# FFN phase: PSUM layout of the gate/up product and of the quantiser's per-block maxima and inverses

A Trainium2 kernel in raw Bass, reviewed for correctness before it was run.

## The reference

~~~python
import numpy as np
import jax
import jax.numpy as jnp
def _softmax(x, axis=-1):
    return jax.nn.softmax(x, axis=axis)
def _gelu(x):
    return jax.nn.gelu(x, approximate=True)
def _silu(x):
    return jax.nn.silu(x)
def _sigmoid(x):
    return jax.nn.sigmoid(x)
def _layernorm(x, axis=-1, eps=1e-05):
    m = jnp.mean(x, axis=axis, keepdims=True)
    v = jnp.var(x, axis=axis, keepdims=True)
    return (x - m) / jnp.sqrt(v + eps)
def _scatter_add(tgt, idx, src, axis=0):
    return tgt.at[idx].add(src)
def _segment_sum(src, seg, n):
    return jax.ops.segment_sum(src, seg, n)
kernel_name = 'mk_macaron_d1_jaxref_r4_230e6f'
def setup_inputs(seed: int=0):
    np.random.seed(seed)
    _w = jnp.asarray
    def _L0_attn_setup():
        import jax, jax.numpy as jnp
        import numpy as np
        B, S, D, H = (2, 256, 256, 16)
        DK = D // H
        DE = D // 8
        SCALE = 1.0 / float(np.sqrt(DK))
        def _reference_tuple_inner(X, Wq, Wk, Wv, Wo, We):
            b, s, d = X.shape
            h, dk = (H, d // H)
            ctx = X @ We.T
            influence = jnp.einsum('bqe,bke->bqk', ctx, ctx)
            def heads(W):
                return (X @ W.T).reshape(b, s, h, dk).transpose(0, 2, 1, 3)
            Q, K, V = (heads(Wq), heads(Wk), heads(Wv))
            scores = jnp.einsum('bhqd,bhkd->bhqk', Q, K) * SCALE + 0.1 * influence[:, None]
            attn = jax.nn.softmax(scores, axis=-1)
            out = jnp.einsum('bhqk,bhkd->bhqd', attn, V)
            out = out.transpose(0, 2, 1, 3).reshape(b, s, d) @ Wo.T
            return (out, attn)
        key = jax.random.key(seed)
        ks = jax.random.split(key, 6)
        p = lambda k, shape: jax.random.normal(k, shape, dtype=jnp.float32) * 0.02
        return {'X': jax.random.normal(ks[0], (B, S, D), dtype=jnp.float32), 'Wq': p(ks[1], (D, D)), 'Wk': p(ks[2], (D, D)), 'Wv': p(ks[3], (D, D)), 'Wo': p(ks[4], (D, D)), 'We': p(ks[5], (DE, D))}
    _L0_attn_in = _L0_attn_setup()
    def _L0_ffn_setup():
        import jax, jax.numpy as jnp
        import numpy as np
        BLOCK = 16
        _GRID = jnp.array([0.0, 0.5, 1.0, 1.5, 2.0, 3.0, 4.0, 6.0], dtype=jnp.float32)
        _MID = jnp.array([0.25, 0.75, 1.25, 1.75, 2.5, 3.5, 5.0], dtype=jnp.float32)
        def fp4_quant_dequant(x):
            shape = x.shape
            xb = x.reshape(shape[:-1] + (shape[-1] // BLOCK, BLOCK))
            scale = jnp.max(jnp.abs(xb), axis=-1, keepdims=True) / 6.0
            scale = jnp.maximum(scale, jnp.float32(1e-12))
            xn = xb / scale
            idx = jnp.searchsorted(_MID, jnp.abs(xn))
            q = _GRID[idx] * jnp.sign(xn) * scale
            return q.reshape(shape)
        def fp4_linear(x, w):
            xq = fp4_quant_dequant(x)
            wq = fp4_quant_dequant(w)
            return jnp.einsum('bsk,nk->bsn', xq, wq)
        key = jax.random.key(seed)
        k1, k2, k3, k4 = jax.random.split(key, 4)
        H, I = (256, 704)
        x = jax.random.normal(k1, (4, 1024, H), dtype=jnp.float32)
        w_gate = jax.random.normal(k2, (I, H), dtype=jnp.float32) * 0.02
        w_up = jax.random.normal(k3, (I, H), dtype=jnp.float32) * 0.02
        w_down = jax.random.normal(k4, (H, I), dtype=jnp.float32) * 0.02
        return {'x': x, 'w_gate': w_gate, 'w_up': w_up, 'w_down': w_down}
    _L0_ffn_in = _L0_ffn_setup()
    _d = {'L0_attn_X': _L0_attn_in['X'], 'L0_attn_Wq': _L0_attn_in['Wq'], 'L0_attn_Wk': _L0_attn_in['Wk'], 'L0_attn_Wv': _L0_attn_in['Wv'], 'L0_attn_Wo': _L0_attn_in['Wo'], 'L0_attn_We': _L0_attn_in['We'], 'L0_ffn_w_gate': _L0_ffn_in['w_gate'], 'L0_ffn_w_up': _L0_ffn_in['w_up'], 'L0_ffn_w_down': _L0_ffn_in['w_down']}
    _x0 = _d['L0_attn_X']
    _d['L0_attn_X'] = jax.random.normal(jax.random.fold_in(jax.random.key(seed), 1), (1, 4096, 256), dtype=_x0.dtype)
    del _x0
    return _d
def reference(L0_attn_X, L0_attn_Wq, L0_attn_Wk, L0_attn_Wv, L0_attn_Wo, L0_attn_We, L0_ffn_w_gate, L0_ffn_w_up, L0_ffn_w_down):
    def _L0_attn_ref(X, Wq, Wk, Wv, Wo, We):
        import jax, jax.numpy as jnp
        import numpy as np
        B, S, D, H = (2, 256, 256, 16)
        DK = D // H
        DE = D // 8
        SCALE = 1.0 / float(np.sqrt(DK))
        def _reference_tuple_inner(X, Wq, Wk, Wv, Wo, We):
            b, s, d = X.shape
            h, dk = (H, d // H)
            ctx = X @ We.T
            influence = jnp.einsum('bqe,bke->bqk', ctx, ctx)
            def heads(W):
                return (X @ W.T).reshape(b, s, h, dk).transpose(0, 2, 1, 3)
            Q, K, V = (heads(Wq), heads(Wk), heads(Wv))
            scores = jnp.einsum('bhqd,bhkd->bhqk', Q, K) * SCALE + 0.1 * influence[:, None]
            attn = jax.nn.softmax(scores, axis=-1)
            out = jnp.einsum('bhqk,bhkd->bhqd', attn, V)
            out = out.transpose(0, 2, 1, 3).reshape(b, s, d) @ Wo.T
            return (out, attn)
        return _reference_tuple_inner(X, Wq, Wk, Wv, Wo, We)[0]
    def _L0_ffn_ref(x, w_gate, w_up, w_down):
        import jax, jax.numpy as jnp
        import numpy as np
        BLOCK = 16
        _GRID = jnp.array([0.0, 0.5, 1.0, 1.5, 2.0, 3.0, 4.0, 6.0], dtype=jnp.float32)
        _MID = jnp.array([0.25, 0.75, 1.25, 1.75, 2.5, 3.5, 5.0], dtype=jnp.float32)
        def fp4_quant_dequant(x):
            shape = x.shape
            xb = x.reshape(shape[:-1] + (shape[-1] // BLOCK, BLOCK))
            scale = jnp.max(jnp.abs(xb), axis=-1, keepdims=True) / 6.0
            scale = jnp.maximum(scale, jnp.float32(1e-12))
            xn = xb / scale
            idx = jnp.searchsorted(_MID, jnp.abs(xn))
            q = _GRID[idx] * jnp.sign(xn) * scale
            return q.reshape(shape)
        def fp4_linear(x, w):
            xq = fp4_quant_dequant(x)
            wq = fp4_quant_dequant(w)
            return jnp.einsum('bsk,nk->bsn', xq, wq)
        gate = fp4_linear(x, w_gate)
        y = fp4_linear(x, w_up)
        h = jax.nn.silu(gate) * y
        return fp4_linear(h, w_down)
    x = L0_attn_X
    x = x + 0.5 * _L0_ffn_ref(_layernorm(x, axis=-1), L0_ffn_w_gate, L0_ffn_w_up, L0_ffn_w_down)
    x = x + _L0_attn_ref(_layernorm(x, axis=-1), L0_attn_Wq, L0_attn_Wk, L0_attn_Wv, L0_attn_Wo, L0_attn_We)
    x = x + 0.5 * _L0_ffn_ref(_layernorm(x, axis=-1), L0_ffn_w_gate, L0_ffn_w_up, L0_ffn_w_down)
    return x
_drawn_inputs = setup_inputs
def setup_inputs(seed=0):
    import zlib
    import numpy as np
    out = dict(_drawn_inputs(seed))
    spreads = {}
    factors = {'L0_attn_Wq': 8.0,
     'L0_attn_Wk': 8.0,
     'L0_attn_Wv': 8.0,
     'L0_attn_Wo': 8.0,
     'L0_attn_We': 8.0}
    for name, (base, spread) in spreads.items():
        noise = np.random.default_rng([zlib.crc32(name.encode()), seed]).standard_normal(out[name].shape)
        drawn = base * np.exp(spread * noise) if base else spread * noise
        out[name] = jnp.asarray(drawn.astype(out[name].dtype))
    for name, factor in factors.items():
        out[name] = (out[name] * factor).astype(out[name].dtype)
    return out
~~~

## The kernel before

This version failed with a data race:

~~~text
PsumBankConflict: PSUM bank conflict (core 0): PE WRITE(y_ps_1) and the earlier DVE WRITE(y_ps_1) both use PSUM bank 7, partitions 0-31, and nothing orders them: the earlier instruction is DVE instruction #126 and engine PE is only synchronized with DVE instructions through #125. Two engines may not access one 2048-byte PSUM bank within the same 32-partition quadrant at the same time, reads included and whether or not their bytes overlap (here partitions 0-127 on DVE and 0-127 on PE): the bank is one single-ported RAM per partition and the hardware does not arbitrate. On trn2 the NEFF runs to completion and NRT reports TRAINIUM_NC_ERROR_TYPE_PSUM_COLLISION (NRT_EXEC_COMPLETED_WITH_ERR, code 1004), a colliding read can return corrupted data and a colliding Activation or DVE write is mostly dropped; measured for every pairing of a PE write, an Activation read or write and a DVE read or write in one block, clean across quadrants and across banks. Order the two with a semaphore wait, or put them on different banks. (neuron-cc's scheduler fences such pairs, in a pass concourse does not run; Tile serializes the accesses to each PSUM bank.)
Prior Instruction I-636 : DVE TensorReduce wait:S[h_ready_1]>=4 out=[dt.float32@y_ps_1_set+376:[[512, 128], [1, 60]]] in=[dt.float32@src1_1_set:[[960, 128], [16, 60], [1, 16]]] op=AluOpType.max axis=AxisListType.X apply_absolute_value=True  update:S[joint_chain_1]++1
[cut]
~~~

Parts that the change does not touch are left out, as marked.

~~~python
from contextlib import ExitStack, contextmanager
import numpy as np
import concourse.bass as bass
from concourse import mybir
F32 = mybir.dt.float32
F32R = mybir.dt.float32r
I32 = mybir.dt.int32
ALU = mybir.AluOpType
ACT = mybir.ActivationFunctionType
AX = mybir.AxisListType
P = 128
T = 4096
TT = T // P
D = 256
KD = D // P
H = 16
DK = D // H
DE = D // 8
I = 704
HI = I // 2
IP = 768
KI = IP // P
BLK = 16
QB = 512
NQB = T // QB
KT = T // P
QT = QB // P
KB = T // 512
STEPS = H * NQB
EPS = 1e-5
SCALE = DK ** -0.5
ABOVE = 1.0 - 2.0 ** -22
# ... lines 33 to 71 left out
class Quant:
    def __init__(self, src, nb, small, xn, step):
        self.src, self.nb, self.xn, self.step = src, nb, xn, step
        self.amax, self.scale, self.inv = small[:, 0, :], small[:, 1, :], small[:, 2, :]
QUANT_STEPS = 6
def quant_front(dve, quants):
    for q, chain in quants:
        chain.settle()
        chain.step(dve.tensor_reduce(q.amax, blocks_of(q.src), AX.X, ALU.max, apply_absolute_value=True))
    for q, chain in quants:
        chain.settle()
        chain.step(dve.tensor_scalar(q.scale, q.amax, 1.0 / 6.0, 1e-12, ALU.mult, ALU.max))
    for q, chain in quants:
        chain.settle()
        chain.step(dve.reciprocal(q.inv, q.scale))
    for q, chain in quants:
        chain.settle()
        chain.step(dve.tensor_scalar(q.inv, q.inv, ABOVE, None, ALU.mult))
    for q, chain in quants:
        chain.settle()
        chain.step(dve.tensor_tensor(blocks_of(q.xn), blocks_of(q.src), spread(q.inv, q.nb), ALU.mult))
    for q, chain in quants:
        chain.settle()
        chain.step(dve.tensor_scalar(q.step.bitcast(I32), q.xn.bitcast(I32), 0x7F800000, None, ALU.bitwise_and))
    last = []
    for q, chain in quants:
        chain.settle()
        last.append(dve.tensor_scalar(q.step, q.step, 1.0, 1.5 * 2.0 ** 22, ALU.max, ALU.mult))
    return last
def quant_back(pool, chain, q, dst, free=None):
    chain(pool.tensor_tensor(q.xn, q.xn, q.step, ALU.add))
    chain(pool.tensor_tensor(q.xn, q.xn, q.step, ALU.subtract))
    if free is not None:
        pool.wait_ge(*free)
    return pool.tensor_tensor(blocks_of(dst), blocks_of(q.xn), spread(q.scale, q.nb), ALU.mult)
def three_products(pe, out, w_hi, w_lo, m_hi, m_lo, start, stop):
    pe.matmul(out, w_hi, m_hi, start=start, stop=False)
    pe.matmul(out, w_hi, m_lo, start=False, stop=False)
    return pe.matmul(out, w_lo, m_hi, start=False, stop=stop)
def weights_phase(nc, sem, weights, ident, sel, x_all, x_in, stats, out_w, dram, w_saved):
    wg, wu, wd, wq, wk, wv, wo, we = weights
    with ExitStack() as ctx:
        sb = lambda name, shape, dt=F32: ctx.enter_context(nc.sbuf_tensor(name, shape, dt))
        RP = 88
        RT = I // RP
# ... lines 117 to 127 left out
        ps = [ctx.enter_context(nc.psum_tensor(f"w_ps{n}", [P, 2, 512], F32)) for n in range(4)]
        X_LOADS = 4
# ... lines 130 to 133 left out
        units = []
        for m, (hi, lo, at) in enumerate([(out_w["gu_hi"], out_w["gu_lo"], 0), (out_w["gu_hi"], out_w["gu_lo"], I)]):
            for k in range(KD):
                turns = [(raw[m][:, t * D + k * P:t * D + (k + 1) * P], RP, t // 4, (t % 4) * RP) for t in range(RT)]
                cols = slice(at, at + I)
                units.append((("ffn", m), turns, lambda q: q[:, 0:2, 0:HI],
                              hi[:, k, cols].rearrange("p (a b) -> p a b", a=2), lo[:, k, cols].rearrange("p (a b) -> p a b", a=2)))
        for k in range(0, KI, 4):
            n = min(4, KI - k)
# ... lines 143 to 155 left out
        with nc.Block() as block:
            @block.sync
            def _(sp):
# ... lines 159 to 165 left out
                for c in range(X_LOADS):
                    tiles = slice(c * TT // X_LOADS, (c + 1) * TT // X_LOADS)
                    sp.dma_start(x_all[:, tiles, :], xv[:, tiles, :]).then_inc(x_loaded[c], 16)
                sp.wait_ge(w_hi_ready, len(units))
# ... lines 170 to 210 left out
            def _(pe):
                pe.wait_ge(ident_ready, 3)
                for u, ((kind, m), turns, *_) in enumerate(units):
# ... lines 214 to 219 left out
                    if u >= 4:
                        pe.wait_ge(w_lo_ready, u - 3)
                    for src, rows, bank, col in turns:
                        last = pe.transpose(ps[u % 4][:, bank, col:col + rows], src, ident[0:rows, 0:rows])
                    last.then_inc(w_turned, 1)
            @block.scalar
# ... lines 226 to 229 left out
def norm_scales(dve, link, norm, var_ready, root_ready):
    stats, mean, var, tmp, rstd, root = norm
    me, mo = stats[:, :, 1], stats[:, :, 4]
    link(dve.tensor_tensor(mean, me, mo, ALU.add))
    link(dve.tensor_scalar(mean, mean, 0.5, None, ALU.mult))
    link(dve.tensor_tensor(tmp, me, mo, ALU.subtract))
    link(dve.tensor_tensor(tmp, tmp, tmp, ALU.mult))
    link(dve.tensor_tensor(var, stats[:, :, 2], stats[:, :, 5], ALU.add))
    link(dve.tensor_scalar(var, var, 1.0 / D, EPS, ALU.mult, ALU.add))
    dve.scalar_tensor_tensor(out=var, in0=tmp, scalar=0.25, in1=var, op0=ALU.mult, op1=ALU.add).then_inc(var_ready, 1)
    dve.wait_ge(var_ready, 1)
    dve.wait_ge(root_ready, 1)
    link(dve.reciprocal(rstd, root))
    link(dve.tensor_tensor(tmp, rstd, rstd, ALU.mult))
    link(dve.tensor_tensor(tmp, tmp, var, ALU.mult))
    link(dve.tensor_scalar(tmp, tmp, -0.5, 1.5, ALU.mult, ALU.add))
    return dve.tensor_tensor(rstd, rstd, tmp, ALU.mult)
MAGIC = 1.5 * 2.0 ** 22
JOINT_STEPS = 4
X_LEAD = 4
def ffn_phase(nc, sem, tag, x_all, norm, ident, reload, w, out, w_saved):
    stats, mean, var, tmp, rstd, root = norm
    with ExitStack() as ctx:
        sb = lambda name, shape, dt=F32: ctx.enter_context(nc.sbuf_tensor(name + tag, shape, dt))
        pb = lambda name, shape: ctx.enter_context(nc.psum_tensor(name + tag, shape, F32))
        sm = lambda name: sem(name + tag)
        J, JP = D + I, D + IP
        NX, NJ = D // BLK, (D + I) // BLK
        xc, sg = sb("xc", [P, D]), sb("sg", [P, I])
        src, xn, step, dst = [[sb(f"{name}{n}", [P, width]) for n in range(2)] for name, width in [("src", J), ("xn", J), ("step", J), ("dst", JP)]]
        scale = [sb(f"scale{n}", [P, NJ]) for n in range(2)]
        around = sb("around", [P, 2])
        xt_hi, xt_lo = sb("xt_hi", [P, KD, P], F32R), sb("xt_lo", [P, KD, P], F32R)
        ht_hi, ht_lo = sb("ht_hi", [P, KI, P], F32R), sb("ht_lo", [P, KI, P], F32R)
        g_ps = pb("g_ps", [P, 4, 512])
        ht_ps = pb("ht_ps", [P, 2, 512])
        xt_ps = pb("xt_ps", [P, 512])
        y_ps = pb("y_ps", [P, 512])
        amax, inv = [[y_ps[:, D + (2 * n + i) * NJ:D + (2 * n + i + 1) * NJ] for n in range(2)] for i in range(2)]
        ht_view = ht_ps[:, :, 0:3 * P]
        three = lambda a: a[:, :, :].rearrange("p (a b) c -> p a (b c)", a=2)
        stats_ready, var_ready, root_ready, rstd_ready = sm("stats_ready"), sm("var_ready"), sm("root_ready"), sm("rstd_ready")
        norm_chain, joint_chain, pool_chain, filled = sm("norm_chain"), sm("joint_chain"), sm("pool_chain"), sm("filled")
        centre_ready, xc_ready, xh_ready = sm("centre_ready"), sm("xc_ready"), sm("xh_ready")
        power_ready, above_ready, step_ready, q_ready = sm("power_ready"), sm("above_ready"), sm("step_ready"), sm("q_ready")
        xt_ready, xhi_ready, xlo_ready = sm("xt_ready"), sm("xhi_ready"), sm("xlo_ready")
        gu_ready, sg_ready, h_ready = sm("gu_ready"), sm("sg_ready"), sm("h_ready")
        ht_ready, hhi_ready, hlo_ready, dn_ready, x_done, stored = sm("ht_ready"), sm("hhi_ready"), sm("hlo_ready"), sm("dn_ready"), sm("x_done"), sm("stored")
        def blocks_at(t):
            return (0 if exists(t + X_LEAD) else NX), (NJ if exists(t) else NX)
        def run(eng, rounds, chains=()):
            first, last = 4, TT - 6
            for t in range(first):
                rounds(t, t % 2)
            with eng.Fori(first, last, 2) as t, ExitStack() as counts:
                for chain, per in chains:
                    counts.enter_context(chain.counting(t, first, last, per))
                for n in range(2):
                    rounds(t + n, n)
            for t in range(last, TT + 4):
                rounds(t, t % 2)
        with nc.Block() as block:
            @block.sync
            def _(sp):
                if out is not None:
                    ov = out.rearrange("a (t p) d -> (a t) p d", p=P)
# ... lines 296 to 303 left out
            def _(pool):
# ... lines 305 to 309 left out
                def joint_back(t, n):
                    lo, hi = blocks_at(t)
                    cols = slice(lo * BLK, hi * BLK)
                    pool.wait_ge(step_ready, t + X_LEAD + 1)
                    chain(pool.tensor_tensor(xn[n][:, cols], xn[n][:, cols], step[n][:, cols], ALU.add))
                    chain(pool.tensor_tensor(xn[n][:, cols], xn[n][:, cols], step[n][:, cols], ALU.subtract))
                    if exists(t + X_LEAD - 2):
                        pool.wait_ge(xt_ready, t + X_LEAD - 1)
                    if exists(t - 2):
                        pool.wait_ge(ht_ready, t - 1)
                    pool.tensor_tensor(blocks_of(dst[n][:, cols]), blocks_of(xn[n][:, cols]), spread(scale[n][:, lo:hi], hi - lo), ALU.mult).then_inc(q_ready, 1)
                def rounds(t, n):
                    if exists(t):
                        joint_back(t, n)
                for t in range(-X_LEAD, 0):
                    joint_back(t, t % 2)
                run(pool, rounds, [(chain, 2)])
            @block.vector
            def _(dve):
                norm_scales(dve, Chain(dve, norm_chain), norm, var_ready, root_ready).then_inc(rstd_ready, 1)
                dve.wait_ge(rstd_ready, 1)
                dve.tensor_scalar(tmp, mean, -1.0, None, ALU.mult).then_inc(centre_ready, 1)
                chain = Chain(dve, joint_chain)
                def x_lo(t):
                    dve.wait_ge(xhi_ready, t + 1)
                    if not is_first(t):
                        dve.wait_ge(gu_ready, t)
                    dve.tensor_tensor(xt_lo[:, :, :].rearrange("p a b -> p (a b)"), xt_ps[:, 0:D],
                                      xt_hi[:, :, :].rearrange("p a b -> p (a b)").bitcast(F32), ALU.subtract).then_inc(xlo_ready, 1)
                def hidden(t, n):
                    dve.wait_ge(sg_ready, t + 1)
                    dve.tensor_tensor(src[n][:, D:J].rearrange("p (a b) -> p a b", a=2), sg[:, :].rearrange("p (a b) -> p a b", a=2),
                                      g_ps[:, 2:4, 0:HI], ALU.mult).then_inc(h_ready, 1)
                def h_lo(t):
                    dve.wait_ge(hhi_ready, t + 1)
                    if not is_first(t):
                        dve.wait_ge(dn_ready, t)
                    dve.tensor_tensor(three(ht_lo), ht_view, three(ht_hi).bitcast(F32), ALU.subtract).then_inc(hlo_ready, 1)
                def residual(t):
                    dve.wait_ge(dn_ready, t + 1)
                    dve.scalar_tensor_tensor(out=x_all[:, t, :], in0=y_ps[:, 0:D], scalar=0.5, in1=x_all[:, t, :],
                                             op0=ALU.mult, op1=ALU.add).then_inc(x_done, 1)
                def statistics(t):
                    dve.wait_ge(x_done, t + 1)
                    dve.bn_stats(stats[:, t, :], x_all[:, t, :]).then_inc(stats_ready, 1)
                def joint_front(t, n):
                    lo, hi = blocks_at(t)
                    cols, small = slice(lo * BLK, hi * BLK), slice(lo, hi)
                    if exists(t + X_LEAD):
                        dve.wait_ge(xh_ready, t + X_LEAD + 1)
                    if exists(t):
                        dve.wait_ge(h_ready, t + 1)
                    chain(dve.tensor_reduce(amax[n][:, small], blocks_of(src[n][:, cols]), AX.X, ALU.max, apply_absolute_value=True))
                    if exists(t + X_LEAD - 2):
                        dve.wait_ge(q_ready, t + X_LEAD - 1)
                    chain(dve.tensor_scalar(scale[n][:, small], amax[n][:, small], 1.0 / 6.0, 1e-12, ALU.mult, ALU.max))
                    chain(dve.reciprocal(inv[n][:, small], scale[n][:, small]))
                    chain(dve.scalar_tensor_tensor(out=blocks_of(xn[n][:, cols]), in0=spread(inv[n][:, small], hi - lo), scalar=ABOVE,
                                                   in1=blocks_of(src[n][:, cols]), op0=ALU.mult, op1=ALU.mult))
                    dve.tensor_scalar(step[n][:, cols].bitcast(I32), xn[n][:, cols].bitcast(I32), 0x7F800000, None, ALU.bitwise_and).then_inc(power_ready, 1)
                def rounds(t, n):
                    if exists(t):
# ... lines 372 to 389 left out
            def _(act):
                act.wait_ge(var_ready, 1)
                act.activation(root, var, ACT.Sqrt).then_inc(root_ready, 1)
                def x_norm(t, n):
                    if not is_first(t):
                        act.wait_ge(xh_ready, t)
                    act.activation(xc[:, :], x_all[:, t, :], ACT.Identity, bias=tmp[:, bass.ds(t, 1)]).then_inc(xc_ready, 1)
                    act.wait_ge(xc_ready, t + 1)
                    if not isinstance(t, int) or t >= 2:
                        act.wait_ge(power_ready, t - 1)
                    act.activation(src[n][:, 0:D], xc[:, :], ACT.Copy, scale=rstd[:, bass.ds(t, 1)]).then_inc(xh_ready, 1)
                def rounder(t, n):
                    lo, hi = blocks_at(t)
                    part = step[n][:, lo * BLK:hi * BLK]
                    act.wait_ge(power_ready, t + X_LEAD + 1)
                    act.activation(part, part, ACT.Relu, scale=MAGIC, bias=around[:, 0:1]).then_inc(above_ready, 1)
                    act.wait_ge(above_ready, t + X_LEAD + 1)
                    act.activation(part, part, ACT.Identity, bias=around[:, 1:2]).then_inc(step_ready, 1)
                def x_hi(t):
                    act.wait_ge(xt_ready, t + 1)
                    if not is_first(t):
                        act.wait_ge(gu_ready, t)
                    act.activation(xt_hi[:, :, :].rearrange("p a b -> p (a b)"), xt_ps[:, 0:D], ACT.Copy).then_inc(xhi_ready, 1)
                def silu(t):
                    act.wait_ge(gu_ready, t + 1)
                    if not is_first(t):
                        act.wait_ge(h_ready, t)
                    act.activation(sg[:, :].rearrange("p (a b) -> p a b", a=2), g_ps[:, 0:2, 0:HI], ACT.Silu).then_inc(sg_ready, 1)
                def h_hi(t):
                    act.wait_ge(ht_ready, t + 1)
                    if not is_first(t):
                        act.wait_ge(dn_ready, t)
                    act.activation(three(ht_hi), ht_view, ACT.Copy).then_inc(hhi_ready, 1)
                def rounds(t, n):
                    if t_before(t, TT + 1):
                        rounder(t - 1, 1 - n)
                    if exists(t + X_LEAD):
                        x_norm(t + X_LEAD, n)
                    if exists(t - 3):
                        h_hi(t - 3)
                    if exists(t + 1):
                        silu(t + 1)
                    if exists(t + 2):
                        x_hi(t + 2)
                act.wait_ge(centre_ready, 1)
                act.wait_ge(filled, 2)
                x_norm(0, 0)
                for t in range(1, X_LEAD):
                    x_norm(t, t % 2)
                    rounder(t - 1 - X_LEAD, (t - 1) % 2)
                x_hi(0)
                silu(0)
                x_hi(1)
                run(act, rounds)
            @block.tensor
            def _(pe):
                def turn_x(t, n):
                    pe.wait_ge(q_ready, t + 1)
                    if not is_first(t):
                        pe.wait_ge(xlo_ready, t)
                    for k in range(KD):
                        last = pe.transpose(xt_ps[:, k * P:(k + 1) * P], dst[n][:, k * P:(k + 1) * P], ident[:, :])
                    last.then_inc(xt_ready, 1)
                def gate_up(t):
                    pe.wait_ge(xlo_ready, t + 1)
                    if not is_first(t):
                        pe.wait_ge(h_ready, t)
                    for j in range(4):
                        cols = slice(j * HI, (j + 1) * HI)
                        for k in range(KD):
                            last = three_products(pe, g_ps[:, j, 0:HI], xt_hi[:, k, :], xt_lo[:, k, :], w["gu_hi"][:, k, cols],
                                                  w["gu_lo"][:, k, cols], k == 0, k == KD - 1)
                    last.then_inc(gu_ready, 1)
                def turn_h(t, n):
                    pe.wait_ge(q_ready, t + X_LEAD + 1)
                    if not is_first(t):
                        pe.wait_ge(hlo_ready, t)
                    for k in range(KI):
                        last = pe.transpose(ht_ps[:, k // 3, (k % 3) * P:(k % 3 + 1) * P], dst[n][:, D + k * P:D + (k + 1) * P], ident[:, :])
                    last.then_inc(ht_ready, 1)
                def down(t):
                    pe.wait_ge(hlo_ready, t + 1)
                    if not is_first(t):
                        pe.wait_ge(x_done, t)
                    for k in range(KI):
                        last = three_products(pe, y_ps[:, 0:D], ht_hi[:, k, :], ht_lo[:, k, :], w["d_hi"][:, k, :], w["d_lo"][:, k, :],
                                              k == 0, k == KI - 1)
                    last.then_inc(dn_ready, 1)
                pe.wait_ge(filled, 4)
                if reload is not None:
                    pe.wait_ge(*reload)
                turn_x(0, 0)
                gate_up(0)
                turn_x(1, 1)
                def rounds(t, n):
                    if exists(t + 1):
                        gate_up(t + 1)
                    if exists(t + 2):
# ... lines 488 to 493 left out
def projection_phase(nc, sem, x_all, norm, ident, w, v_all, scratch):
    stats, mean, var, tmp, rstd, root = norm
    with ExitStack() as ctx:
        sb = lambda name, shape, dt=F32: ctx.enter_context(nc.sbuf_tensor(name, shape, dt))
        xh = sb("p_xh", [P, QT, D])
        xt_hi, xt_lo = [[sb(f"p_xt_{part}{n}", [P, KD, QB], F32R) for n in range(2)] for part in ("hi", "lo")]
        s_hi, s_lo = [[sb(f"p_s_{part}{n}", [P, 6, QB], F32R) for n in range(2)] for part in ("hi", "lo")]
        xt_ps = ctx.enter_context(nc.psum_tensor("p_xt_ps", [P, KD, QB], F32))
        out_ps = ctx.enter_context(nc.psum_tensor("p_out_ps", [P, 6, 512], F32))
# ... lines 503 to 506 left out
        PROD = [("q", 0, 0), ("q", P, 1), ("k", 0, 2), ("k", P, 3), ("e", 0, 4)]
        V_BANKS = [5, 1]
        SPLITS = [(0, SCALE, 0), (1, SCALE, 1), (2, 1.0, 2), (3, 1.0, 3), (4, 1.0, 4), (4, 0.1, 5)]
        SPLIT_BY = [1, 2, 3, 4, 6]
        NP, NS = len(PROD) + len(V_BANKS), len(SPLITS)
        SAVES = 14
        NEXT_AFTER = 3
        with nc.Block() as block:
            @block.sync
            def _(sp):
                def body(b, n):
                    cols = slice(b * QB, (b + 1) * QB) if isinstance(b, int) else bass.ds(b * QB, QB)
                    for slot in range(NS):
                        sp.wait_ge(hi_ready, NS * b + slot + 1)
                        sp.wait_ge(lo_ready, NS * b + slot + 1)
                        hi, lo = s_hi[n][:, slot, :].bitcast(F32), s_lo[n][:, slot, :].bitcast(F32)
                        if slot < 4:
                            name, rows = "qk"[slot // 2], slice(slot % 2 * P, (slot % 2 + 1) * P)
                            sp.dma_start(scratch[name + "_hi"][rows, cols], hi).then_inc(saved[n], 16)
                            sp.dma_start(scratch[name + "_lo"][rows, cols], lo).then_inc(saved[n], 16)
                        else:
                            dst, parts = (scratch["c_key"], (hi, lo, hi)) if slot == 4 else (scratch["c_query"], (hi, hi, lo))
                            for i, part in enumerate(parts):
                                sp.dma_start(dst[i * DE:(i + 1) * DE, cols], part[0:DE, :]).then_inc(saved[n], 16)
                in_pairs(sp, NQB, body)
                for n in range(2):
                    sp.wait_ge(saved[n], 16 * SAVES * NQB // 2)
            @block.vector
            def _(dve):
# ... lines 536 to 538 left out
                def x_norm(b):
                    if not is_first(b):
                        dve.wait_ge(xt_ready, b)
                    for j in range(QT):
                        t = b * QT + j
                        last = dve.tensor_scalar(xh[:, j, :], x_all[:, t, :], mean[:, bass.ds(t, 1)], rstd[:, bass.ds(t, 1)],
                                                 ALU.subtract, ALU.mult)
                    last.then_inc(xh_ready, 1)
                def x_lo(b, n):
                    dve.wait_ge(xhi_ready, b + 1)
                    dve.tensor_tensor(xt_lo[n][:, :, :], xt_ps[:, :, :], xt_hi[n][:, :, :].bitcast(F32), ALU.subtract).then_inc(xlo_ready, 1)
                def body(b, n):
                    if not isinstance(b, int) or b >= 2:
                        dve.wait_ge(saved[n], 8 * SAVES * (b - n))
                    for i, (bank, scale, slot) in enumerate(SPLITS):
# ... lines 554 to 558 left out
                        dve.scalar_tensor_tensor(out=s_lo[n][:, slot, :], in0=out_ps[:, bank, :], scalar=scale, in1=s_hi[n][:, slot, :].bitcast(F32),
                                                 op0=ALU.mult, op1=ALU.subtract).then_inc(lo_ready, 1)
                x_norm(0)
                x_lo(0, 0)
                in_pairs(dve, NQB, body)
            @block.scalar
            def _(act):
                act.wait_ge(var_ready, 1)
                act.activation(root, var, ACT.Sqrt).then_inc(root_ready, 1)
                def x_hi(b, n):
                    act.wait_ge(xt_ready, b + 1)
                    if not isinstance(b, int) or b >= 2:
                        act.wait_ge(out_ready, NP * (b - 1))
                    act.activation(xt_hi[n][:, :, :], xt_ps[:, :, :], ACT.Copy).then_inc(xhi_ready, 1)
                def body(b, n):
                    if not isinstance(b, int) or b >= 2:
# ... lines 575 to 591 left out
            def _(pe):
# ... lines 593 to 600 left out
                def body(b, n):
                    pe.wait_ge(xlo_ready, b + 1)
                    for name, col, bank in PROD:
                        if bank == NEXT_AFTER and has_next(b):
                            turn(b + 1)
                        if not is_first(b):
                            pe.wait_ge(lo_ready, NS * (b - 1) + SPLIT_BY[bank])
                            if bank == V_BANKS[1]:
                                pe.wait_ge(v_copied, 2 * b)
                        cols = slice(col, col + P)
                        for k in range(KD):
                            last = three_products(pe, out_ps[:, bank, :], w[name + "_hi"][:, k, cols], w[name + "_lo"][:, k, cols],
                                                  xt_hi[n][:, k, :], xt_lo[n][:, k, :], k == 0, k == KD - 1)
                        last.then_inc(out_ready, 1)
                    for v, bank in enumerate(V_BANKS):
                        if v == 1:
                            pe.wait_ge(lo_ready, NS * b + SPLIT_BY[bank])
                        for i in range(2):
                            tok = slice((2 * v + i) * P, (2 * v + i + 1) * P)
                            for k in range(KD):
                                last = three_products(pe, out_ps[:, bank, i * D:(i + 1) * D], xt_hi[n][:, k, tok], xt_lo[n][:, k, tok],
                                                      w["v_hi"][:, k, :], w["v_lo"][:, k, :], k == 0, k == KD - 1)
                        last.then_inc(out_ready, 1)
                turn(0)
                in_pairs(pe, NQB, body)
COARSE = 3
RING = 4
GROUP = 2
PAIRS = KT // 2
NG = PAIRS // GROUP
UNITS = QT * KB
AHEAD = 8
FINISH_AFTER = 15
SUMS_AFTER = 1
RESULT_AFTER = 2
HALF = P // 2
M_ROW = 2 * DK
def attention_phase(nc, sem, sel, v_all, scratch):
    with ExitStack() as ctx:
        sb = lambda name, shape, dt=F32: ctx.enter_context(nc.sbuf_tensor(name, shape, dt))
# ... lines 641 to 650 left out
        fine = [ctx.enter_context(nc.psum_tensor(f"fine{n}", [P, 2, QB], F32)) for n in range(2)]
        coarse = [ctx.enter_context(nc.psum_tensor(f"coarse{n}", [P, 512], F32)) for n in range(COARSE)]
        o_ps = ctx.enter_context(nc.psum_tensor("o_ps", [P, QB], F32))
        o_fin = coarse[(FINISH_AFTER + 1) % COARSE][:, 0:P]
        half_rows = lambda r, first, count: slice(r * HALF + first, r * HALF + first + count)
        filled, v_filled = sem("filled"), sem("v_filled")
        c_loaded = sem("c_loaded")
# ... lines 658 to 665 left out
        P_LEAD, V_LEAD, F_LEAD, N_LEAD, O_LEAD = 2, RING // GROUP, 1, 1, 1
        STORES = 16 * (QT + 1)
        R_LEAD = 2 * STORES
        C_DMAS, K_DMAS, KB_DMAS, Q_DMAS, MQ_DMAS, M_DMAS = 16 * 6, 16 * 4, 16 * 2, 16 * 10, 16 * 6, 16 * 2 * QT
# ... lines 670 to 681 left out
        with nc.Block() as block:
# ... lines 683 to 704 left out
            def _(sp):
# ... lines 706 to 709 left out
                def load_keys_b(n, head):
                    for r in range(2):
                        src = scratch["k_hi"][bass.ds(head * DK, DK), :]
                        sp.dma_start(in_blocks(key_b[n][half_rows(r, 0, DK), :]), every_other(src, r)).then_inc(kb_loaded[n], 16)
                def load_keys_a(n, head):
                    for r in range(2):
                        for i, name in enumerate(("k_hi", "k_lo")):
                            src = scratch[name][bass.ds(head * DK, DK), :]
                            sp.dma_start(in_blocks(key_a[n][half_rows(r, i * DK, DK), :]), every_other(src, r)).then_inc(k_loaded[n], 16)
                def where(s):
                    if isinstance(s, int):
                        return slice(s // NQB * DK, (s // NQB + 1) * DK), slice(s % NQB * QB, (s % NQB + 1) * QB)
                    return bass.ds((s // NQB) % H * DK, DK), bass.ds(s % NQB * QB, QB)
                def load_operand_a(n, buffers, s, loaded):
                    rows, cols = where(s)
                    for r in range(2):
                        for i in range(2):
                            sp.dma_start(buffers[n][half_rows(r, i * DK, DK), :].bitcast(F32), scratch["q_hi"][rows, cols]).then_inc(loaded[n], 16)
                        sp.dma_start(buffers[n][half_rows(r, DE, DE), :].bitcast(F32), scratch["c_query"][0:DE, cols]).then_inc(loaded[n], 16)
                def load_queries(n, s):
                    load_operand_a(n, query_a, s, q_loaded)
                    rows, cols = where(s)
                    for r in range(2):
                        sp.dma_start(query_c[n][half_rows(r, 0, HALF), :].bitcast(F32), scratch["c_query"][DE:DE + HALF, cols]).then_inc(q_loaded[n], 16)
                        sp.dma_start(query_b[n][half_rows(r, 0, DK), :].bitcast(F32), scratch["q_lo"][rows, cols]).then_inc(q_loaded[n], 16)
                def load_max(s, n):
                    sp.wait_ge(neg_ready, s + 1)
# ... lines 737 to 797 left out
            def _(pe):
# ... lines 799 to 813 left out
                def scores(s, half, kp, i):
                    cols = slice(i * P, (i + 1) * P)
                    pe.wait_ge(probs_ready, P_LEAD + PAIRS * s + i - 1)
                    for r in range(2):
                        pe.matmul(fine[i % 2][:, r, :], key_a[kp][half_rows(r, 0, HALF), cols], query_a[half][half_rows(r, 0, HALF), :], start=True, stop=False)
                    for r in range(2):
                        pe.matmul(fine[i % 2][:, r, :], key_c[half_rows(r, 0, HALF), cols], query_c[half][half_rows(r, 0, HALF), :], start=False, stop=False)
                    if i == 0:
                        pe.wait_ge(m_loaded[half], M_DMAS // 2 * (s - half) + M_DMAS)
                    for r in range(2):
                        last = pe.matmul(fine[i % 2][:, r, :], key_b[kp][half_rows(r, 0, M_ROW + 1), cols], query_b[half][half_rows(r, 0, M_ROW + 1), :],
                                         start=False, stop=True)
                    last.then_inc(fine_ready, 1)
# ... lines 827 to 940 left out
def output_phase(nc, sem, x_all, norm, w_dram, w, scratch, ffn_dram, ffn_w, ffn_reload):
    stats = norm[0]
    with ExitStack() as ctx:
        sb = lambda name, shape, dt=F32: ctx.enter_context(nc.sbuf_tensor(name, shape, dt))
        sums, inv = sb("o_sums", [P, QB]), sb("o_inv", [P, QB])
        at, scale, at_hi, at_lo = [[sb(f"o_{part}{n}", [P, KD, QB], dt) for n in range(2)]
                                   for part, dt in [("at", F32), ("scale", F32), ("at_hi", F32R), ("at_lo", F32R)]]
        y_ps = [ctx.enter_context(nc.psum_tensor(f"o_y_ps{n}", [P, QT, D], F32)) for n in range(2)]
# ... lines 949 to 951 left out
        LOADS = 16 * KD * 2
        tiled = lambda rows: rows.rearrange("h (c t) -> (h c) t", t=QB)
        with nc.Block() as block:
            @block.sync
            def _(sp):
# ... lines 957 to 959 left out
                def load_values(b, n):
                    tok = slice(b * QB, (b + 1) * QB) if isinstance(b, int) else bass.ds(b * QB, QB)
                    for k in range(KD):
                        sp.dma_start(at[n][:, k, :], scratch["attended"][k * P:(k + 1) * P, tok]).then_inc(loaded[n], 16)
                def load_scales(b, n):
                    tok = slice(b * QB, (b + 1) * QB) if isinstance(b, int) else bass.ds(b * QB, QB)
                    heads = P // DK
                    for k in range(KD):
                        src = scratch["inv_sums"][k * heads:(k + 1) * heads, tok].unsqueeze(1).to_broadcast([heads, DK, QB])
                        sp.dma_start(scale[n][:, k, :], src).then_inc(loaded[n], 16)
                def body(b, n):
                    if has_next(b):
# ... lines 972 to 976 left out
                sp.wait_ge(inv_ready, 1)
                sp.dma_start(tiled(scratch["inv_sums"]), inv[:, :]).then_inc(inv_saved, 16)
                sp.wait_ge(inv_saved, 16)
                load_scales(0, 0)
# ... lines 981 to 1006 left out
            def _(dve):
                def divide(b, n):
                    dve.wait_ge(loaded[n], LOADS * (b // 2 + 1) if isinstance(b, int) else LOADS // 2 * (b - n) + LOADS)
                    dve.tensor_tensor(at[n][:, :, :], at[n][:, :, :], scale[n][:, :, :], ALU.mult).then_inc(at_ready, 1)
                def split(b, n):
                    dve.wait_ge(ahi_ready, b + 1)
                    dve.tensor_tensor(at_lo[n][:, :, :], at[n][:, :, :], at_hi[n][:, :, :].bitcast(F32), ALU.subtract).then_inc(alo_ready, 1)
                def body(b, n):
# ... lines 1015 to 1017 left out
                    xb = x_all[:, b * QT:(b + 1) * QT, :] if isinstance(b, int) else x_all[:, bass.ds(b * QT, QT), :]
                    dve.tensor_tensor(xb, y_ps[n][:, :, :], xb, ALU.add).then_inc(x_done, 1)
                    if has_next(b):
                        split(b + 1, 1 - n)
# ... lines 1022 to 1024 left out
                dve.wait_ge(sums_loaded, 16)
                dve.reciprocal(inv[:, :], sums[:, :]).then_inc(inv_ready, 1)
                divide(0, 0)
                split(0, 0)
                in_pairs(dve, NQB, body)
                dve.wait_ge(stats_done, TT)
def macaron_kernel(nc, x, wq, wk, wv, wo, we, w_gate, w_up, w_down, out):
    with ExitStack() as ctx:
        sem = lambda name: ctx.enter_context(nc.semaphore(name))
        def sbufs(stack, shapes):
            return {name: stack.enter_context(nc.sbuf_tensor(name, shape, dt)) for name, (shape, dt) in shapes.items()}
        FFN_W = {"gu_hi": ([P, KD, 2 * I], F32R), "gu_lo": ([P, KD, 2 * I], F32R), "d_hi": ([P, KI, D], F32R), "d_lo": ([P, KI, D], F32R)}
        OUT_W = {"o_hi": ([P, KD, D], F32R), "o_lo": ([P, KD, D], F32R)}
        ATTN_W = {f"{n}_{part}": ([P, KD, P if n == "e" else D], F32R) for n in "qkve" for part in ("hi", "lo")}
        dram = {name: nc.dram_tensor("saved_" + name, shape, F32, kind="Internal").ap() for name, (shape, dt) in {**FFN_W, **OUT_W}.items()}
        scratch = {name: nc.dram_tensor("scratch_" + name, [rows, T], F32, kind="Internal").ap()
# ... lines 1041 to 1047 left out
        with ExitStack() as values:
            v_all = values.enter_context(nc.sbuf_tensor("v_all", [P, H, TT, DK], F32))
# ... lines 1050 to 1064 left out
INS = ["L0_attn_X", "L0_attn_Wq", "L0_attn_Wk", "L0_attn_Wv", "L0_attn_Wo", "L0_attn_We", "L0_ffn_w_gate", "L0_ffn_w_up", "L0_ffn_w_down"]
def kernel(**inputs):
# ... lines 1067 to 1070 left out
    for name in INS:
        a = np.ascontiguousarray(inputs[name])
        arrays[f"in_{name}"] = a
        args.append(nc.dram_tensor(f"in_{name}", a.shape, mybir.dt.from_np(a.dtype), kind="ExternalInput").ap())
    args.append(nc.dram_tensor("out_x", (1, T, D), F32, kind="ExternalOutput").ap())
# ... lines 1076 to 1078 left out
~~~

## The change

The FFN phase gives the quantiser's small vectors, `amax` and `inv`, a PSUM bank of their own, `small_ps`, instead of the free columns beside the down product in `y_ps`. To pay for it, the gate/up product is packed from four half-filled banks into three: 1408 contiguous columns, computed as pieces of 512, 512 and 384. `silu` and `hidden` then read the gate and up halves as plain 704-column slices. Arithmetic, schedule and semaphores stay as they were.

~~~diff
--- before.py
+++ after.py
@@ -260,13 +260,14 @@
         scale = [sb(f"scale{n}", [P, NJ]) for n in range(2)]
         around = sb("around", [P, 2])
         xt_hi, xt_lo = sb("xt_hi", [P, KD, P], F32R), sb("xt_lo", [P, KD, P], F32R)
         ht_hi, ht_lo = sb("ht_hi", [P, KI, P], F32R), sb("ht_lo", [P, KI, P], F32R)
-        g_ps = pb("g_ps", [P, 4, 512])
+        g_ps = pb("g_ps", [P, 3 * 512])
         ht_ps = pb("ht_ps", [P, 2, 512])
         xt_ps = pb("xt_ps", [P, 512])
         y_ps = pb("y_ps", [P, 512])
-        amax, inv = [[y_ps[:, D + (2 * n + i) * NJ:D + (2 * n + i + 1) * NJ] for n in range(2)] for i in range(2)]
+        small_ps = pb("small_ps", [P, 512])
+        amax, inv = [[small_ps[:, (2 * n + i) * NJ:(2 * n + i + 1) * NJ] for n in range(2)] for i in range(2)]
         ht_view = ht_ps[:, :, 0:3 * P]
         three = lambda a: a[:, :, :].rearrange("p (a b) c -> p a (b c)", a=2)
         stats_ready, var_ready, root_ready, rstd_ready = sm("stats_ready"), sm("var_ready"), sm("root_ready"), sm("rstd_ready")
         norm_chain, joint_chain, pool_chain, filled = sm("norm_chain"), sm("joint_chain"), sm("pool_chain"), sm("filled")
@@ -337,10 +338,9 @@
                     dve.tensor_tensor(xt_lo[:, :, :].rearrange("p a b -> p (a b)"), xt_ps[:, 0:D],
                                       xt_hi[:, :, :].rearrange("p a b -> p (a b)").bitcast(F32), ALU.subtract).then_inc(xlo_ready, 1)
                 def hidden(t, n):
                     dve.wait_ge(sg_ready, t + 1)
-                    dve.tensor_tensor(src[n][:, D:J].rearrange("p (a b) -> p a b", a=2), sg[:, :].rearrange("p (a b) -> p a b", a=2),
-                                      g_ps[:, 2:4, 0:HI], ALU.mult).then_inc(h_ready, 1)
+                    dve.tensor_tensor(src[n][:, D:J], sg[:, :], g_ps[:, I:2 * I], ALU.mult).then_inc(h_ready, 1)
                 def h_lo(t):
                     dve.wait_ge(hhi_ready, t + 1)
                     if not is_first(t):
                         dve.wait_ge(dn_ready, t)
@@ -413,9 +413,9 @@
                 def silu(t):
                     act.wait_ge(gu_ready, t + 1)
                     if not is_first(t):
                         act.wait_ge(h_ready, t)
-                    act.activation(sg[:, :].rearrange("p (a b) -> p a b", a=2), g_ps[:, 0:2, 0:HI], ACT.Silu).then_inc(sg_ready, 1)
+                    act.activation(sg[:, :], g_ps[:, 0:I], ACT.Silu).then_inc(sg_ready, 1)
                 def h_hi(t):
                     act.wait_ge(ht_ready, t + 1)
                     if not is_first(t):
                         act.wait_ge(dn_ready, t)
@@ -453,12 +453,12 @@
                 def gate_up(t):
                     pe.wait_ge(xlo_ready, t + 1)
                     if not is_first(t):
                         pe.wait_ge(h_ready, t)
-                    for j in range(4):
-                        cols = slice(j * HI, (j + 1) * HI)
+                    for j in range(0, 2 * I, 512):
+                        cols = slice(j, min(j + 512, 2 * I))
                         for k in range(KD):
-                            last = three_products(pe, g_ps[:, j, 0:HI], xt_hi[:, k, :], xt_lo[:, k, :], w["gu_hi"][:, k, cols],
+                            last = three_products(pe, g_ps[:, cols], xt_hi[:, k, :], xt_lo[:, k, :], w["gu_hi"][:, k, cols],
                                                   w["gu_lo"][:, k, cols], k == 0, k == KD - 1)
                     last.then_inc(gu_ready, 1)
                 def turn_h(t, n):
                     pe.wait_ge(q_ready, t + X_LEAD + 1)
~~~

## The check

The check is the build for the chip, then a run in the instruction-level simulator with its race detector on. The run must end, and the outputs must be finite and agree with the reference within bounds. The ways it can end:

A. it passes
B. a data race: two accesses to the same memory (SBUF, PSUM or DRAM) that nothing orders, a PSUM bank conflict among them
C. a semaphore race: a wait that different increments can meet, or an increment or clear that is not ordered with a wait and can change what the wait sees
D. deadlock or hang: instructions wait on each other for ever, whether the build finds the cycle, the simulator stops, or the run times out
E. NaN or inf turns up in an output or on the way
F. wrong values: finite, but they differ from the reference by more than the check allows
G. a read of memory that was never written or still holds another tile's data, or an access out of bounds
H. the build refuses the kernel: no space, an operand or instruction that the hardware rules do not allow, or a check of the builder such as low-precision accumulation
I. the chip stops the program with an error

## The review, before the run

**Bank budget.** `g_ps` 3 + `ht_ps` 2 + `xt_ps` 1 + `y_ps` 1 + `small_ps` 1 = 8, exactly PSUM. SBUF is unchanged.

**Gate/up pieces.** `range(0, 2 * I, 512)` gives 0:512, 512:1024 and 1024:1408. Each stays in one bank and holds one accumulation group, so no start flag clears another group's bits. The projection phase already uses 512-wide F32R moving operands. `gu_hi` holds gate at 0:704 and up at 704:1408, matching both readers. Per-element summation order is unchanged.

**Bank 1 of `g_ps`.** ACT (`silu`, 512:704) and DVE (`hidden`, 704:1024) now share it. `hidden` waits `sg_ready >= t + 1`. The next `silu` waits for `gu_ready`, and `gate_up` waits `h_ready >= t`. Safe.

**`small_ps`.** Only DVE touches it, and the chain orders it. Each instruction has at most one PSUM tensor input, and all are fp32. The reported conflict is gone.

**`y_ps`, `xt_ps`, `ht_ps`.** `down` waits `x_done`, `turn_x` waits `xlo_ready` and `turn_h` waits `hlo_ready`. Each reader waits for the producer. Safe.

**`src`, `sg`, `dst`.** `x_norm` waits `power_ready >= t - 1`, `silu` waits `h_ready`, and Pool waits `xt_ready`/`ht_ready` before writing `dst`. Safe.

**`scale[n]`, `xn[n]`, `step[n]`: least trust.** DVE rewrites these in `joint_front(t)` while Pool's `joint_back(t - 2)` may still read them. The only direct guard is:

`if exists(t + X_LEAD - 2): dve.wait_ge(q_ready, t + X_LEAD - 1)`

- Joint steps run from -4 to 31, so a predecessor exists for every t from -2 to 31.
- With `X_LEAD = 4` the guard tests `exists(t + 2)`. `exists` is not shown, but it must be false at 32 and above, because it also guards `x_norm(t + X_LEAD)` over 32 tiles.
- At t = 30 and 31 the wait is therefore skipped. With a lead of 2 the same test would have been exact.

At t = 30, DVE needs `q_ready >= 33`, meaning `joint_back(28)` is finished. Its last direct wait, in `joint_front(29)`, was for 32.

Indirect paths to 33:
- `turn_x(32)` does not exist, so `turn_h(28)` is the only other instruction that waits for 33.
- `turn_h(28)` first needs `hlo_ready >= 28`, that is `h_lo(27)`, which follows ACT's `h_hi(27)` in ACT round 30.
- Its direct consumer `h_hi(28)` is in ACT round 31, after `rounder(30)`, which itself waits for `joint_front(30)`.
- `gate_up(30)` precedes `turn_h(28)`: `silu(30)` is in ACT round 29, ahead of `h_hi(27)`. `hidden(30)` therefore brings nothing newer.
- `residual(27)`, which waits for `down(27)`, could report `turn_h(28)` only if `down(27)` came after it on PE and `residual(27)` came before `joint_front(30)`. The old report shows DVE's reduce with `h_ready>=4` (tile 3) running before PE's first write of `y_ps`, which is `down(0)`. So `residual(0)` follows `joint_front(3)`, and by the same order `residual(27)` follows `joint_front(30)`.

Nothing then orders DVE's write of `scale[0][:, 16:60]` against Pool's final multiply of step 28, which reads those columns. The later writes of `xn[0]` and `step[0]` are exposed in the same way. Step 31 against step 29 repeats it on buffer 1. The old run stopped near tile 3 of the first FFN, so it says nothing about this tail.

**Counts otherwise.** `JOINT_STEPS = 4` matches the four chained instructions, and Pool's 2 matches its two. `q_ready`, `power_ready` and `step_ready` each total 36. The dynamic loop covers t = 4..25, so `t + X_LEAD` reaches at most 29. No circular wait was found.

**Numerics.** The Relu/Identity pair yields MAGIC·max(step, 1) exactly for powers up to 4, given `around` holds ∓MAGIC in lines not shown. The padding of `dst` is guarded by `filled`.

The remaining doubt is an extra tail wait in the omitted DVE lines.

A 25, B 64, C 2, D 2, E 1, F 3, G 1, H 2, I 0.

Forecast: B.

## The result

The version failed with a data race.

~~~text
RaceCondition: Single-core race (core 0)
WRITE(scale0_1) without proper synchronization with prior op READ(scale0_1) which is Pool instruction #124, but this WRITE is only synchronized with Pool instructions through #121.
Prior Instruction I-481 :  PL TensorTensor wait:S[ht_ready_1]>=27 out=[dt.float32@dst0_1_set+256:[[1024, 128], [1, 704]]] in=[dt.float32@xn0_1_set+256:[[960, 128], [1, 704]], dt.float32@scale0_1_set+16:[[60, 128], [1, 44], [0, 16]]] op=AluOpType.mult  update:S[q_ready_1]++1
Current Instruction I-872 : DVE TensorScalarPtr wait:S[joint_chain_1]>=137 out=[dt.float32@scale0_1_set+16:[[60, 128], [1, 44]]] in=[dt.float32@small_ps_1_set+16:[[512, 128], [1, 44]], 0.16666666666666666, 0.000000000001] op0=AluOpType.mult reverse0=False op1=AluOpType.max reverse1=False apply_transpose=False is_tensor_scalar_addr=False is_scalar_tensor_tensor=False is_tensor_tensor_scan=False negate_second_output=False  update:S[joint_chain_1]++1
~~~

## The repair

A later version passed the same check. Against the failing version:

~~~diff
--- before.py
+++ after.py
@@ -354,19 +354,19 @@
                     dve.bn_stats(stats[:, t, :], x_all[:, t, :]).then_inc(stats_ready, 1)
                 def joint_front(t, n):
                     lo, hi = blocks_at(t)
                     cols, small = slice(lo * BLK, hi * BLK), slice(lo, hi)
                     if exists(t + X_LEAD):
                         dve.wait_ge(xh_ready, t + X_LEAD + 1)
                     if exists(t):
                         dve.wait_ge(h_ready, t + 1)
                     chain(dve.tensor_reduce(amax[n][:, small], blocks_of(src[n][:, cols]), AX.X, ALU.max, apply_absolute_value=True))
-                    if exists(t + X_LEAD - 2):
+                    if not isinstance(t, int) or t + X_LEAD >= 2:
                         dve.wait_ge(q_ready, t + X_LEAD - 1)
                     chain(dve.tensor_scalar(scale[n][:, small], amax[n][:, small], 1.0 / 6.0, 1e-12, ALU.mult, ALU.max))
                     chain(dve.reciprocal(inv[n][:, small], scale[n][:, small]))
                     chain(dve.scalar_tensor_tensor(out=blocks_of(xn[n][:, cols]), in0=spread(inv[n][:, small], hi - lo), scalar=ABOVE,
                                                    in1=blocks_of(src[n][:, cols]), op0=ALU.mult, op1=ALU.mult))
                     dve.tensor_scalar(step[n][:, cols].bitcast(I32), xn[n][:, cols].bitcast(I32), 0x7F800000, None, ALU.bitwise_and).then_inc(power_ready, 1)
                 def rounds(t, n):
                     if exists(t):
                         hidden(t, n)
~~~

## Why

**The fault.** DVE's `joint_front(t)` rewrites `scale[n]`, `xn[n]` and `step[n]`. Pool's `joint_back(t - 2)` read the same buffers. One wait was meant to keep them apart:

`if exists(t + X_LEAD - 2):`
`dve.wait_ge(q_ready, t + X_LEAD - 1)`

Pool raises `q_ready` once per step, and steps run from -4 to 31, which is 36 increments. Step s finishes at value s + 5. A predecessor two steps back exists for t = -2 to 31. With `X_LEAD = 4` the guard tests `exists(t + 2)`, which asks whether tile t + 2 exists. At t = 30 and 31 that is tile 32 or 33, and `TT` is 32, so the wait is left out.

**The message, counted out.**
- The Pool read waits `ht_ready_1 >= 27`. The code waits for `t - 1`, so this is step 28.
- Its range `+16:[[60, 128], [1, 44]...` is `lo = NX = 16`, `hi = 60`. This shows that `exists(32)` is false, the same test that drops the wait at t = 30.
- The DVE write waits `joint_chain_1 >= 137`. Each step chains four instructions. Steps -4 to 29 are 34 steps, or 136, and the reduce of step 30 is the 137th. The write is therefore the `tensor_scalar` of step 30, on buffer 0, the buffer of step 28.
- A step has three Pool instructions, so if #124 is the last of step 28, #121 is the last of step 27. That is `q_ready = 32`, the value DVE waited for in `joint_front(29)`.

The missing wait would have asked for 33, exactly step 28. No other path brought DVE that knowledge: in the printed code `turn_h(28)` is the only other waiter for 33, and its result reaches ACT in `h_hi(28)`, after `rounder(30)`, which itself waits for `joint_front(30)`. The remaining DVE order is partly left out, but the detector's "#121" decides it.

**Where it came from.** The change did not create this. The guard is the same in the version before, whose reported reduce carried `h_ready_1 >= 4`, that is t = 3. That run ended long before step 30. Giving `small_ps` its own bank removed the reported `y_ps` conflict and let the run reach the tail.

**The repair.** It replaces the condition with `if not isinstance(t, int) or t + X_LEAD >= 2:`. The wait is now emitted for every t from -2 to 31, with 33 at t = 30 and 34 at t = 31. Both are below the total of 36. The one wait stands before the writes of `scale`, `xn` and `step`, so it orders all three. This is a cure: a real semaphore wait on the completion of the reading step. The repair has no other line.

The similar guard in Pool, `if exists(t + X_LEAD - 2): pool.wait_ge(xt_ready, ...)`, is rightly left alone. `xt_ready` counts tiles and ends at 32. A wait for 33 there would never be met (not run), and steps 28 to 31 write no x columns of `dst`.

**Not settled.** The run stopped at its first report. The same hazard on `xn[0]` and `step[0]`, and step 31 against step 29 on buffer 1, follow from the code but were not reported.

## On a chip

The fault is real in the program: the Trainium skill's "Trainium Architecture — The Big Picture" says engines run in parallel, synchronise only through semaphores, and that unsynchronised access to the same memory is a real hazard. If DVE got ahead, Pool's multiply of step 28 would take step 30's scales, and tile 28's hidden values would be wrong with nothing in the code to notice. Whether the timing on a chip ever allows that is not shown.

## The review in hindsight

The review was right in letter, buffer, columns and steps: "Nothing then orders DVE's write of `scale[0][:, 16:60]` against Pool's final multiply of step 28". The deciding step was to compare the span of steps, "from -4 to 31", with the span of the guard's test, and to see that "At t = 30 and 31 the wait is therefore skipped". It then looked for an indirect path to 33 rather than stopping at the missing wait, and its "last direct wait ... was for 32" agrees with the tool's #121.

One link was weaker than it was stated. "PE's first write of `y_ps`, which is `down(0)`" is not in the old message as printed, which names neither the trip of that PE write nor whether it was the first. The place of `residual(27)` after `joint_front(30)` rested on that reading, since the DVE round order is left out. The run bears the conclusion out, and the review did keep the omitted DVE lines as its remaining doubt.

## What to carry to other kernels

In a software pipeline with a lead, check each guarded wait against the range of what its semaphore counts. `q_ready` counted 36 steps and `xt_ready` 32 tiles, so the same `exists(...)` test was right for one and dropped the last two waits of the other. Work out the first and last trips by hand, for each reuse of a double buffer. When a repair removes an early failure, trace the untouched code after that point too, because the failed run stopped before reaching it.
